# A change to a kernel

A Trainium2 kernel in Tile for eight cores. Each change is traced through the code before it is run; then its result is given, and at the end why.

## The inputs

From the reference program:

~~~python
kernel_name = 'mk_rec_standalone_d1_rec_r8_756f7b'
_drawn_inputs = setup_float32
def setup_float32(seed: int=0):
    np.random.seed(seed)
    _w = jnp.asarray
    def _rec_inputs():
        import jax
        import jax.numpy as jnp
        _rk = jax.random.key(0)
        r_x = -7.10856e-05 + 0.999911 * jax.random.normal(jax.random.fold_in(_rk, 1), (512, 512, 64), jnp.float32)
        return r_x
    r_x = _rec_inputs()
    def _L0_rec_setup():
        import jax, jax.numpy as jnp
        import numpy as np
        B, DIM, C = (256, 512, 64)
        INTER = DIM // 4
        EPS = 1e-05
        key = jax.random.key(0)
        ks = jax.random.split(key, 14)
        def n(k, shape, scale=0.05):
            return jax.random.normal(k, shape, dtype=jnp.float32) * scale
        return {'x': jax.random.normal(ks[0], (B, DIM, C), dtype=jnp.float32), 'W1': n(ks[1], (C, INTER, DIM)), 'b1': n(ks[2], (C, INTER)), 'g1': 1.0 + n(ks[3], (C, INTER)), 'be1': n(ks[4], (C, INTER)), 'm1': n(ks[5], (C, INTER)), 'v1': jax.random.uniform(ks[6], (C, INTER), dtype=jnp.float32, minval=0.5, maxval=1.5), 'W2': n(ks[7], (C, DIM, INTER)), 'b2': n(ks[8], (C, DIM)), 'g2': 1.0 + n(ks[9], (C, DIM)), 'be2': n(ks[10], (C, DIM)), 'm2': n(ks[11], (C, DIM)), 'v2': jax.random.uniform(ks[12], (C, DIM), dtype=jnp.float32, minval=0.5, maxval=1.5)}
    _L0_rec_all = _L0_rec_setup()
    _L0_rec_in = {k: v for k, v in _L0_rec_all.items() if k in ('W1', 'b1', 'g1', 'be1', 'm1', 'v1', 'W2', 'b2', 'g2', 'be2', 'm2', 'v2')}
    del _L0_rec_all
    return {'r_x': r_x, 'L0_rec_W1': _L0_rec_in['W1'], 'L0_rec_b1': _L0_rec_in['b1'], 'L0_rec_g1': _L0_rec_in['g1'], 'L0_rec_be1': _L0_rec_in['be1'], 'L0_rec_m1': _L0_rec_in['m1'], 'L0_rec_v1': _L0_rec_in['v1'], 'L0_rec_W2': _L0_rec_in['W2'], 'L0_rec_b2': _L0_rec_in['b2'], 'L0_rec_g2': _L0_rec_in['g2'], 'L0_rec_be2': _L0_rec_in['be2'], 'L0_rec_m2': _L0_rec_in['m2'], 'L0_rec_v2': _L0_rec_in['v2']}
def setup_float32(seed=0):
    import zlib
    import numpy as np
    out = dict(_drawn_inputs(seed))
    spreads = {}
    factors = {'L0_rec_b1': 5.659,
     'L0_rec_g1': 4.965,
     'L0_rec_be1': 5.899,
     'L0_rec_m1': 5.697,
     'L0_rec_g2': 200.0,
     'L0_rec_be2': 24.268,
     'L0_rec_v2': 21.836}
    for name, (base, spread) in spreads.items():
        noise = np.random.default_rng([zlib.crc32(name.encode()), seed]).standard_normal(out[name].shape)
        drawn = base * np.exp(spread * noise) if base else spread * noise
        out[name] = jnp.asarray(drawn.astype(out[name].dtype))
    for name, factor in factors.items():
        out[name] = (out[name] * factor).astype(out[name].dtype)
    return out
def setup_inputs():
    return {k: jnp.asarray(v).astype(jnp.bfloat16) for k, v in setup_float32(0).items()}
~~~

## The kernel

This version passes the check below.

~~~python
from contextlib import ExitStack
from concourse import bass, mybir
from concourse.kernels.custom_comms.operand import get_peer_info
from concourse.libnrt import ArmIdentity
from concourse.masks import make_identity
BF = mybir.dt.bfloat16
F32 = mybir.dt.float32
ACT = mybir.ActivationFunctionType
ALU = mybir.AluOpType
EPS = 1e-5
AXES = ("core_a", "core_b", "hbm")
def input_shard_spec():
    spec = {"r_x": (None, None, AXES)}
    for n in ("W1", "W2"):
        spec["L0_rec_" + n] = (AXES, None, None)
    for n in ("b1", "g1", "be1", "m1", "v1", "b2", "g2", "be2", "m2", "v2"):
        spec["L0_rec_" + n] = (AXES, None)
    return spec
def kernel(tc, ins, outs):
    nc = tc.nc
    ET = mybir.EngineType
    x = ins["r_x"]
    p = {k[len("L0_rec_"):]: v for k, v in ins.items() if k != "r_x"}
    out = outs[0]
    NC = 8
    NJ = 4
    NQ = 4
    NSLOT = 5
    NCH = NJ * NQ
    arms = [ArmIdentity(k, n=128) for k in range(128)]
    by_logical = {a.logical: a for a in arms}
    def credit_table():
        rows = []
        for a in arms:
            row, used = [], 0
            if a.logical % 8 == 0:
                for r in (4, 5, 6, 7, 1, 2, 3):
                    to = by_logical[a.logical + r]
                    free = get_peer_info(a.pa, to.pa).peer_dma_mask & ~used
                    bit = free & -free
                    used |= bit
                    row.append((int(to), bit.bit_length() - 1))
            rows.append(tuple(row))
        return tuple(rows)
    table = credit_table()
    with ExitStack() as es:
        const = es.enter_context(tc.tile_pool(name="const", bufs=1))
        raw = es.enter_context(tc.tile_pool(name="raw", bufs=4))
        work = es.enter_context(tc.tile_pool(name="work", bufs=2))
        ypool = es.enter_context(tc.tile_pool(name="ypool", bufs=5))
        opool = es.enter_context(tc.tile_pool(name="opool", bufs=4))
        tp = es.enter_context(tc.psum_pool(name="tp", bufs=3))
        hp = es.enter_context(tc.psum_pool(name="hp", bufs=2))
        yp = es.enter_context(tc.psum_pool(name="yp", bufs=3))
        recv = [const.tile([128, 7, 128, 8], BF, name=f"recv{s}") for s in range(NSLOT)]
        xn = [raw.tile([128, 512, NC], BF, name="x0", tag="raw")]
        W1n = raw.tile([128, NC, 512], BF, name="W1n", tag="raw")
        W2n = raw.tile([128, NQ, NC, 128], BF, name="W2n", tag="raw")
        prm = const.tile([40, 5, 128], BF, name="prm")
        ident = const.tile([128, 128], BF, name="ident")
        w1v = p["W1"][:, :, :].rearrange("c i d -> i c d")
        w2v = p["W2"][:, :, :].rearrange("c (q d) i -> d q c i", d=128)
        def load_w1(c0):
            nc.sync.dma_start(out=W1n[:, c0:c0 + 2, :], in_=w1v[:, c0:c0 + 2, :])
        def load_w2(q):
            nc.sync.dma_start(out=W2n[:, q, :, :], in_=w2v[:, q, :, :])
        def load_p(eng, nm, layer):
            n = ("v", "g", "b", "m", "be").index(nm)
            if layer == 1:
                eng.dma_start(out=prm[32:40, n, :], in_=p[nm + "1"][:, :])
            else:
                eng.dma_start(
                    out=prm[0:32, n, :], in_=p[nm + "2"][:, :].flatten().rearrange("(r e) -> r e", e=128)
                )
        identf = const.tile([128, 128], F32, name="identf")
        sel = const.tile([64, NQ, 128], BF, name="sel")
        mask = const.tile([64, NC], BF, name="mask")
        selc = const.tile([64, NQ], BF, name="selc")
        epsc = const.tile([40, 1], F32, name="epsc")
        st = const.tile([40, 2, 128], F32, name="st")
        sq = const.tile([40, 128], F32, name="sq")
        tmp = const.tile([40, 128], F32, name="tmpf")
        rs = const.tile([40, 128], F32, name="rs")
        hilo = const.tile([64, 128], BF, name="hilo")
        t2 = const.tile([64, NC, 128], BF, name="t2")
        stT = const.tile([128, 2, 40], F32, name="stT")
        W1T = const.tile([128, NC, 4, 128], BF, name="W1T")
        W2T = const.tile([128, NQ, NC, 128], BF, name="W2T")
        warm = const.tile([128, 512], BF, name="warm")
        def w1_pair(c0, act=False):
            t = tp.tile([128, 2, 4, 128], BF, name="w1t", tag="tp")
            for c in range(2):
                for k in range(4):
                    nc.tensor.transpose(t[:, c, k, :], W1n[:, c0 + c, k * 128:(k + 1) * 128], ident[:])
            if act:
                nc.scalar.copy(W1T[:, c0:c0 + 2, :, :], t[:])
            else:
                nc.vector.tensor_copy(W1T[:, c0:c0 + 2, :, :], t[:])
        def w2_scale(q):
            s = stT[:, 0, 0:32].rearrange("p (c q) -> p q c", q=NQ)[:, q, :]
            nc.vector.tensor_tensor(
                W2n[:, q, :, :], W2n[:, q, :, :], s[:, :, None].to_broadcast([128, NC, 128]), op=ALU.mult
            )
        def w2_turn(q, act=False):
            t = tp.tile([128, NC, 128], BF, name="w2t", tag="tp")
            for c in range(NC):
                nc.tensor.transpose(t[:, c, :], W2n[:, q, c, :], ident[:])
            if act:
                nc.scalar.copy(W2T[:, q, :, :], t[:])
            else:
                nc.vector.tensor_copy(W2T[:, q, :, :], t[:])
        def x_part(j, xT, c0, k0, act=False):
            t = tp.tile([128, 4, 2, 128], BF, name="xt", tag="tp")
            for c in range(4):
                for k in range(2):
                    d = slice((k0 + k) * 128, (k0 + k + 1) * 128)
                    nc.tensor.transpose(t[:, c, k, :], xn[j][:, d, c0 + c], ident[:])
            if act:
                nc.scalar.copy(xT[:, :, k0:k0 + 2, :], t[:])
            else:
                nc.vector.tensor_copy(xT[:, :, k0:k0 + 2, :], t[:])
        def hidden_mm(xT, c0):
            ph = hp.tile([128, 2, 128], F32, name="ph", tag="h")
            for c in range(2):
                for k in range(4):
                    nc.tensor.matmul(
                        ph[:, c, :], W1T[:, c0 + c, k, :], xT[:, c0 % 4 + c, k, :], start=(k == 0), stop=(k == 3)
                    )
            return ph
        def hidden_act(ph, hT, c0):
            for c in range(2):
                cc = 32 + c0 + c
                nc.scalar.activation(
                    hT[:, c0 + c, :], ph[:, c, :], ACT.Relu,
                    bias=stT[:, 1, cc:cc + 1], scale=stT[:, 0, cc:cc + 1],
                )
        def second_mm(hT, q, c0):
            py = yp.tile([128, 4, 128], F32, name="py", tag="y")
            for c in range(4):
                nc.tensor.matmul(py[:, c, :], hT[:, c0 + c, :], W2T[:, q, c0 + c, :], start=(c == 0), stop=False)
            nc.tensor.matmul(py[:], sel[:, q, :], t2[:, c0:c0 + 4, :], start=False, stop=True)
            return py
        def second_act(py, y, q, c0):
            d = slice(q % 2 * 128, q % 2 * 128 + 128)
            nc.scalar.activation(y[:, d, c0:c0 + 4].rearrange("p d c -> p c d"), py[:], ACT.Sigmoid)
        def second(hT, y, q):
            for c0 in (0, 4):
                second_act(second_mm(hT, q, c0), y, q, c0)
        for j in range(1, NJ):
            xn.append(raw.tile([128, 512, NC], BF, name=f"x{j}", tag="raw"))
        def load_x(eng, j, parts=1):
            n = 512 // parts
            for i in range(parts):
                eng.dma_start(
                    out=xn[j][:, i * n:(i + 1) * n, :], in_=x[j * 128:(j + 1) * 128, i * n:(i + 1) * n, :]
                )
        ys = {}
        def new_y(j, h):
            ys[j, h] = ypool.tile([128, 256, NC], BF, name="y", tag="y")
            return ys[j, h]
        cc = es.enter_context(
            tc.collective(
                replica_groups=[list(range(8))], shared_outs=[r[:] for r in recv], sems=NCH + 3 + NSLOT
            )
        )
        got, credits = cc.sems[:NCH + 3], cc.sems[NCH + 3:]
        def inc_total(arm, base):
            return sum(
                get_peer_info(by_logical[base + r].pa, arm.pa).peer_dma_mask.bit_count() for r in range(1, 8)
            )
        def send(k, d0, nd, sem, loads=()):
            j, q = divmod(k, NQ)
            s = k % NSLOT
            for arm in tc.SwitchCoreId([ET.Pool], n=128):
                rank = arm.logical % 8
                base = arm.logical - rank
                if rank == 0:
                    if k == 0 and d0 == 0:
                        cc.wait_entry_barrier(synchronizes=[recv[0][:]])
                    if k >= NSLOT:
                        cc.wait_inc(credits[s], 1, block_collective=True)
                    cc.wait_inc(sem, inc_total(arm, base), acquire=[recv[s][:, :, d0:d0 + nd, :]])
                else:
                    if k >= NSLOT:
                        cc.wait_inc(credits[s], 1, acquire=[recv[s][:]], block_collective=True)
                    to = by_logical[base].pa
                    info = get_peer_info(arm.pa, to)
                    dy = q % 2 * 128 + d0
                    cc.remote_dma(
                        recv[s][:, rank - 1, d0:d0 + nd, :].rearrange("p d c -> p (d c)"),
                        ys[j, q // 2][:, dy:dy + nd, :].rearrange("p d c -> p (d c)"),
                        remote_sem=sem, pid=to.pnc, routing_id=to.rid,
                        dma_engine_mask=info.peer_dma_mask,
                    )
                    for i in loads:
                        load_x(nc.gpsimd, i, 4)
        def assemble(k, d0, nd):
            j, q = divmod(k, NQ)
            s = k % NSLOT
            with tc.If(pid == 0):
                dy = q % 2 * 128 + d0
                o = opool.tile([128, 64, 64], BF, name="o", tag="o")
                nc.vector.tensor_copy(o[:, 0:nd, 0:8], ys[j, q // 2][:, dy:dy + nd, :])
                nc.vector.tensor_copy(
                    o[:, 0:nd, 8:64].rearrange("p d (r c) -> p r d c", c=8), recv[s][:, :, d0:d0 + nd, :]
                )
                dq = q * 128 + d0
                nc.sync.dma_start(out=out[j * 128:(j + 1) * 128, dq:dq + nd, :], in_=o[:, 0:nd, :])
        def block(j):
            hT = work.tile([128, NC, 128], BF, name="hT", tag="hT")
            y = None
            for c0 in (0, 4):
                xT = work.tile([128, 4, 4, 128], BF, name="xT", tag="xT")
                x_part(j, xT, c0, 0)
                x_part(j, xT, c0, 2)
                for c in (c0, c0 + 2):
                    hidden_act(hidden_mm(xT, c), hT, c)
                yield
            for h in range(2):
                y = new_y(j, h)
                second(hT, y, 2 * h)
                second(hT, y, 2 * h + 1)
                yield
        xT = [work.tile([128, 4, 4, 128], BF, name="xT", tag="xT") for _ in range(2)]
        hT = work.tile([128, NC, 128], BF, name="hT", tag="hT")
        y0 = new_y(0, 0)
        with tc.manual_schedule():
            nc.sync.dma_start(out=xn[0][:, 0:128, :], in_=x[0:128, 0:128, :])
            load_p(nc.scalar, "v", 2)
            nc.sync.dma_start(out=xn[0][:, 128:256, :], in_=x[0:128, 128:256, :])
            load_p(nc.scalar, "v", 1)
            nc.scalar.preload_act_table(ACT.Sqrt)
            for nm in ("g", "b", "m"):
                load_p(nc.scalar, nm, 2)
            make_identity(nc, ident[:])
            for nm, layer in (("g", 1), ("b", 1), ("m", 1), ("be", 1), ("be", 2)):
                load_p(nc.gpsimd, nm, layer)
            nc.sync.dma_start(out=xn[0][:, 256:512, :], in_=x[0:128, 256:512, :])
            load_w1(0)
            load_w1(2)
            load_w2(0)
            load_w1(4)
            load_w1(6)
            for q in range(1, NQ):
                load_w2(q)
            load_x(nc.sync, 1)
            nc.vector.memset(warm[:], 0.0)
            nc.vector.memset(epsc[:], EPS)
            pid = nc.partition_id(engines=[ET.SP, ET.DVE])
            nc.vector.tensor_copy(identf[:], ident[:])
            nc.vector.tensor_reduce(
                mask[:], ident[0:64, 0:64].rearrange("r (n c q) -> r c n q", n=2, q=NQ),
                axis=mybir.AxisListType.XY, op=ALU.max,
            )
            nc.vector.tensor_reduce(
                selc[:], ident[0:64, 0:64].rearrange("r (c q) -> r q c", q=NQ),
                axis=mybir.AxisListType.X, op=ALU.max,
            )
            nc.vector.tensor_copy(sel[:], selc[:, :, None].to_broadcast([64, NQ, 128]))
            wp = yp.tile([128, 512], F32, name="wp", tag="y")
            def warm_up(n):
                for _ in range(n):
                    nc.tensor.matmul(wp[:], warm[:, 0:128], warm[:], start=True, stop=True)
            warm_up(8)
            nc.scalar.activation(sq[:], prm[:, 0, :], ACT.Sqrt, bias=epsc[:])
            nc.scalar.preload_act_table(ACT.Sigmoid)
            nc.vector.reciprocal(rs[:], sq[:])
            x_part(0, xT[0], 0, 0)
            x_part(0, xT[1], 4, 0, act=True)
            x_part(0, xT[0], 0, 2)
            x_part(0, xT[1], 4, 2, act=True)
            l1 = slice(32, 40)
            l2 = slice(0, 32)
            nc.vector.tensor_tensor(st[:, 0, :], rs[:], prm[:, 1, :], op=ALU.mult)
            w1_pair(0)
            w1_pair(2, act=True)
            nc.vector.tensor_tensor(tmp[l1, :], prm[l1, 2, :], prm[l1, 3, :], op=ALU.subtract)
            nc.vector.tensor_tensor(tmp[l1, :], tmp[l1, :], st[l1, 0, :], op=ALU.mult)
            nc.vector.tensor_tensor(st[l1, 1, :], tmp[l1, :], prm[l1, 4, :], op=ALU.add)
            pst = yp.tile([128, 2, 40], F32, name="pst", tag="y")
            nc.tensor.transpose(pst[:, 0, :], st[:, 0, :], identf[0:40, 0:40])
            nc.tensor.transpose(pst[:, 1, 32:40], st[l1, 1, :], identf[l1, l1])
            nc.vector.tensor_copy(stT[:, 0, :], pst[:, 0, :])
            nc.vector.tensor_copy(stT[:, 1, 32:40], pst[:, 1, 32:40])
            nc.gpsimd.tensor_tensor(tmp[l2, :], prm[l2, 2, :], prm[l2, 3, :], op=ALU.subtract)
            nc.gpsimd.tensor_tensor(tmp[l2, :], tmp[l2, :], st[l2, 0, :], op=ALU.mult)
            nc.gpsimd.tensor_tensor(tmp[l2, :], tmp[l2, :], prm[l2, 4, :], op=ALU.add)
            nc.gpsimd.tensor_copy(hilo[0:32, :], tmp[l2, :])
            nc.gpsimd.tensor_tensor(hilo[32:64, :], tmp[l2, :], hilo[0:32, :], op=ALU.subtract)
            for c0 in (0, 4):
                nc.gpsimd.tensor_tensor(
                    t2[:, c0:c0 + 4, :], hilo[:, None, :].to_broadcast([64, 4, 128]),
                    mask[:, c0:c0 + 4, None].to_broadcast([64, 4, 128]), op=ALU.mult,
                )
            hidden_act(hidden_mm(xT[0], 0), hT, 0)
            hidden_act(hidden_mm(xT[0], 2), hT, 2)
            w2_scale(0)
            w1_pair(4)
            hidden_act(hidden_mm(xT[1], 4), hT, 4)
            w1_pair(6)
            w2_turn(0)
            hidden_act(hidden_mm(xT[1], 6), hT, 6)
            second(hT, y0, 0)
            send(0, 0, 32, got[NCH])
            send(0, 32, 32, got[NCH + 1])
            send(0, 64, 64, got[0])
            with tc.If(pid == 0):
                load_x(nc.sync, 2)
            w2_scale(1)
            w2_turn(1)
            second(hT, y0, 1)
            send(1, 0, 64, got[NCH + 2])
            send(1, 64, 64, got[1], loads=[2])
            w2_scale(2)
            assemble(0, 0, 32)
            y1 = new_y(0, 1)
            w2_turn(2)
            second(hT, y1, 2)
            send(2, 0, 128, got[2], loads=[3])
            assemble(0, 32, 32)
            w2_scale(3)
            assemble(0, 64, 64)
            w2_turn(3)
            second(hT, y1, 3)
            send(3, 0, 128, got[3])
            steps = block(1)
            for k in range(1, NCH):
                j = k // NQ
                if k % NQ == 0 and j + 1 < NJ:
                    steps = block(j + 1)
                if k >= NQ:
                    send(k, 0, 128, got[k])
                if k < NCH - NSLOT + 1:
                    s = (k - 1) % NSLOT
                    cc.remote_sem_update_broadcast(credits[s], signals=table, release=[recv[s][:]])
                assemble(k, 0, 64)
                assemble(k, 64, 64)
                if k == 2:
                    with tc.If(pid == 0):
                        load_x(nc.sync, 3)
                if j + 1 < NJ:
                    next(steps)
                if k == 3:
                    next(steps)
~~~

## The check

Each version is built for the chip and then run in the instruction-level simulator with its race detector on. The run must end, and the outputs must be finite and agree with the reference within bounds. A version can fail by a data race, a semaphore race, a deadlock, NaN or inf, wrong values, a read of memory that it has not written, or a refusal by the build. The simulator fills memory that was never written with NaN and refuses most reads of bytes that still belong to an earlier tile. Tile gives a tile its slot at its first write; tiles of one tag take their slots in the order in which the code first writes them, while other ready work may be reordered; a deadlock over slots is found when the kernel is built.

## Change 1, to the kernel above

~~~diff
--- before.py
+++ after.py
@@ -55,15 +55,15 @@
         recv = [const.tile([128, 7, 128, 8], BF, name=f"recv{s}") for s in range(NSLOT)]
         xn = [raw.tile([128, 512, NC], BF, name="x0", tag="raw")]
         W1n = raw.tile([128, NC, 512], BF, name="W1n", tag="raw")
-        W2n = raw.tile([128, NQ, NC, 128], BF, name="W2n", tag="raw")
+        W2n = raw.tile([128, 2, NC, 2, 128], BF, name="W2n", tag="raw")
         prm = const.tile([40, 5, 128], BF, name="prm")
         ident = const.tile([128, 128], BF, name="ident")
         w1v = p["W1"][:, :, :].rearrange("c i d -> i c d")
-        w2v = p["W2"][:, :, :].rearrange("c (q d) i -> d q c i", d=128)
+        w2v = p["W2"][:, :, :].rearrange("c (h p e) i -> h p c (e i)", h=2, e=2)
         def load_w1(c0):
             nc.sync.dma_start(out=W1n[:, c0:c0 + 2, :], in_=w1v[:, c0:c0 + 2, :])
-        def load_w2(q):
-            nc.sync.dma_start(out=W2n[:, q, :, :], in_=w2v[:, q, :, :])
+        def load_w2(h):
+            nc.sync.dma_start(out=W2n[:, h, :, :, :].rearrange("p c e i -> p c (e i)"), in_=w2v[h, :, :, :])
         def load_p(eng, nm, layer):
             n = ("v", "g", "b", "m", "be").index(nm)
             if layer == 1:
@@ -83,7 +83,8 @@
         rs = const.tile([40, 128], F32, name="rs")
         hilo = const.tile([64, 128], BF, name="hilo")
         t2 = const.tile([64, NC, 128], BF, name="t2")
-        stT = const.tile([128, 2, 40], F32, name="stT")
+        stT = const.tile([128, 2, 8], F32, name="stT")
+        s2T = const.tile([128, NC, 2, 2], F32, name="s2T")
         W1T = const.tile([128, NC, 4, 128], BF, name="W1T")
         W2T = const.tile([128, NQ, NC, 128], BF, name="W2T")
         warm = const.tile([128, 512], BF, name="warm")
@@ -96,19 +97,24 @@
                 nc.scalar.copy(W1T[:, c0:c0 + 2, :, :], t[:])
             else:
                 nc.vector.tensor_copy(W1T[:, c0:c0 + 2, :, :], t[:])
-        def w2_scale(q):
-            s = stT[:, 0, 0:32].rearrange("p (c q) -> p q c", q=NQ)[:, q, :]
+        def w2_scale(h, c0):
+            w = W2n[:, h, c0:c0 + 4, :, :]
             nc.vector.tensor_tensor(
-                W2n[:, q, :, :], W2n[:, q, :, :], s[:, :, None].to_broadcast([128, NC, 128]), op=ALU.mult
-            )
-        def w2_turn(q, act=False):
-            t = tp.tile([128, NC, 128], BF, name="w2t", tag="tp")
-            for c in range(NC):
-                nc.tensor.transpose(t[:, c, :], W2n[:, q, c, :], ident[:])
+                w, w, s2T[:, c0:c0 + 4, h, :, None].to_broadcast([128, 4, 2, 128]), op=ALU.mult
+            )
+        def w2_turn(q, c0, act=False):
+            t = tp.tile([128, 4, 64, 2], BF, name="w2t", tag="tp")
+            p0 = q % 2 * 64
+            for c in range(4):
+                for e in range(2):
+                    nc.tensor.transpose(
+                        t[:, c, :, e], W2n[p0:p0 + 64, q // 2, c0 + c, e, :], ident[p0:p0 + 64, p0:p0 + 64]
+                    )
+            o = W2T[:, q, c0:c0 + 4, :].rearrange("i c (p e) -> i c p e", e=2)
             if act:
-                nc.scalar.copy(W2T[:, q, :, :], t[:])
+                nc.scalar.copy(o, t[:])
             else:
-                nc.vector.tensor_copy(W2T[:, q, :, :], t[:])
+                nc.vector.tensor_copy(o, t[:])
         def x_part(j, xT, c0, k0, act=False):
             t = tp.tile([128, 4, 2, 128], BF, name="xt", tag="tp")
             for c in range(4):
@@ -129,7 +135,7 @@
             return ph
         def hidden_act(ph, hT, c0):
             for c in range(2):
-                cc = 32 + c0 + c
+                cc = c0 + c
                 nc.scalar.activation(
                     hT[:, c0 + c, :], ph[:, c, :], ACT.Relu,
                     bias=stT[:, 1, cc:cc + 1], scale=stT[:, 0, cc:cc + 1],
@@ -241,8 +247,7 @@
             load_w2(0)
             load_w1(4)
             load_w1(6)
-            for q in range(1, NQ):
-                load_w2(q)
+            load_w2(1)
             load_x(nc.sync, 1)
             nc.vector.memset(warm[:], 0.0)
             nc.vector.memset(epsc[:], EPS)
@@ -273,15 +278,25 @@
             l2 = slice(0, 32)
             nc.vector.tensor_tensor(st[:, 0, :], rs[:], prm[:, 1, :], op=ALU.mult)
             w1_pair(0)
+            pst = yp.tile([128, 2, 40], F32, name="pst", tag="y")
+            for e in range(2):
+                for par in range(2):
+                    nc.tensor.transpose(
+                        pst[par * 64:par * 64 + 64, e, 0:32], st[l2, 0, e::2], identf[l2, l2]
+                    )
+            nc.tensor.transpose(pst[:, 0, 32:40], st[l1, 0, :], identf[l1, l1])
             w1_pair(2, act=True)
+            for par in range(2):
+                pp = slice(par * 64, par * 64 + 64)
+                nc.vector.tensor_copy(
+                    s2T[pp, :, :, :],
+                    pst[pp, :, 0:32].rearrange("p e (c h r) -> p r c h e", h=2, r=2)[:, par, :, :, :],
+                )
+            nc.vector.tensor_copy(stT[:, 0, :], pst[:, 0, 32:40])
             nc.vector.tensor_tensor(tmp[l1, :], prm[l1, 2, :], prm[l1, 3, :], op=ALU.subtract)
             nc.vector.tensor_tensor(tmp[l1, :], tmp[l1, :], st[l1, 0, :], op=ALU.mult)
+            w2_scale(0, 0)
             nc.vector.tensor_tensor(st[l1, 1, :], tmp[l1, :], prm[l1, 4, :], op=ALU.add)
-            pst = yp.tile([128, 2, 40], F32, name="pst", tag="y")
-            nc.tensor.transpose(pst[:, 0, :], st[:, 0, :], identf[0:40, 0:40])
-            nc.tensor.transpose(pst[:, 1, 32:40], st[l1, 1, :], identf[l1, l1])
-            nc.vector.tensor_copy(stT[:, 0, :], pst[:, 0, :])
-            nc.vector.tensor_copy(stT[:, 1, 32:40], pst[:, 1, 32:40])
             nc.gpsimd.tensor_tensor(tmp[l2, :], prm[l2, 2, :], prm[l2, 3, :], op=ALU.subtract)
             nc.gpsimd.tensor_tensor(tmp[l2, :], tmp[l2, :], st[l2, 0, :], op=ALU.mult)
             nc.gpsimd.tensor_tensor(tmp[l2, :], tmp[l2, :], prm[l2, 4, :], op=ALU.add)
@@ -292,35 +307,46 @@
                     t2[:, c0:c0 + 4, :], hilo[:, None, :].to_broadcast([64, 4, 128]),
                     mask[:, c0:c0 + 4, None].to_broadcast([64, 4, 128]), op=ALU.mult,
                 )
-            hidden_act(hidden_mm(xT[0], 0), hT, 0)
-            hidden_act(hidden_mm(xT[0], 2), hT, 2)
-            w2_scale(0)
+            ph0 = hidden_mm(xT[0], 0)
+            ph1 = hidden_mm(xT[0], 2)
+            nc.tensor.transpose(pst[:, 1, 32:40], st[l1, 1, :], identf[l1, l1])
+            nc.vector.tensor_copy(stT[:, 1, :], pst[:, 1, 32:40])
+            hidden_act(ph0, hT, 0)
+            hidden_act(ph1, hT, 2)
             w1_pair(4)
+            w2_turn(0, 0)
+            w1_pair(6)
+            w2_scale(0, 4)
             hidden_act(hidden_mm(xT[1], 4), hT, 4)
-            w1_pair(6)
-            w2_turn(0)
+            py0 = second_mm(hT, 0, 0)
             hidden_act(hidden_mm(xT[1], 6), hT, 6)
-            second(hT, y0, 0)
+            w2_turn(0, 4)
+            py1 = second_mm(hT, 0, 4)
+            second_act(py0, y0, 0, 0)
+            second_act(py1, y0, 0, 4)
             send(0, 0, 32, got[NCH])
             send(0, 32, 32, got[NCH + 1])
             send(0, 64, 64, got[0])
             with tc.If(pid == 0):
                 load_x(nc.sync, 2)
-            w2_scale(1)
-            w2_turn(1)
+                load_x(nc.sync, 3)
+            w2_turn(1, 0)
+            w2_turn(1, 4)
             second(hT, y0, 1)
             send(1, 0, 64, got[NCH + 2])
             send(1, 64, 64, got[1], loads=[2])
-            w2_scale(2)
+            w2_scale(1, 0)
             assemble(0, 0, 32)
             y1 = new_y(0, 1)
-            w2_turn(2)
+            w2_scale(1, 4)
+            w2_turn(2, 0)
+            w2_turn(2, 4)
+            assemble(0, 32, 32)
+            w2_turn(3, 0)
+            w2_turn(3, 4)
             second(hT, y1, 2)
             send(2, 0, 128, got[2], loads=[3])
-            assemble(0, 32, 32)
-            w2_scale(3)
             assemble(0, 64, 64)
-            w2_turn(3)
             second(hT, y1, 3)
             send(3, 0, 128, got[3])
             steps = block(1)
@@ -335,9 +361,6 @@
                     cc.remote_sem_update_broadcast(credits[s], signals=table, release=[recv[s][:]])
                 assemble(k, 0, 64)
                 assemble(k, 64, 64)
-                if k == 2:
-                    with tc.If(pid == 0):
-                        load_x(nc.sync, 3)
                 if j + 1 < NJ:
                     next(steps)
                 if k == 3:
~~~

### Trace

1. The hunks in order:
- `W2n` becomes `[128, 2, NC, 2, 128]` (tag raw), with a new `w2v` view and two loads instead of four.
- `stT` shrinks to `[128, 2, 8]`, and `s2T [128, NC, 2, 2]` F32 is new.
- `w2_scale(h, c0)` works on half the channels.
- `w2_turn(q, c0)` transposes 64 partitions into `t[:, c, :, e]` (tag tp).
- `hidden_act` indexes `cc = c0 + c`.
- `pst` (tag y) is allocated earlier, gets four 32-row transposes and one 8-row transpose, and receives the bias transpose later.
- The first-block order changes, with `ph0`, `ph1`, `py0`, `py1` held open.
- rank 0's `load_x(nc.sync, 3)` moves from k == 2 to beside the load of x2.

2. W2 layout. In `"c (h p e) i -> h p c (e i)"`, 512 = 2·128·2, so d = 256h + 2p + e. The pair (e i) has strides 128 and 1 and merges into a run of 256. The destination `W2n[:, h, ...]` is [128, 8, 256], matching the source. `W2n` holds 2·8·2·128 = 4096 elements per partition, as before, so the raw slot is unchanged. Output block q = d // 128 = 2h + p // 64, and `p0 = q % 2 * 64` with `q // 2` selects exactly that. Indices agree.

3. Scales. `prm[0:32]` has row r = 4c + q and column d mod 128. Since d mod 128 = 2(p mod 64) + e, `st[l2, 0, e::2]` is [32, 64], and its transpose puts p mod 64 on 64 partitions. The copy splits 32 columns as `(c h r)` and takes r = par, giving [64, 8, 2, 2] for `s2T[pp]`. For partition 70, c = 3, h = 1, e = 0: r = 1, row 15, column 12, so d = 256 + 140 = 396 = 3·128 + 12. Correct. `stT[:, 0, :]` takes columns 32..39, and `cc` runs 0..7. Every byte of `s2T` is written before `w2_scale(0, 0)` in program order.

4. Scale before turn. `w2_scale(0, 0)` precedes `w2_turn(0, 0)`, `w2_scale(0, 4)` precedes `w2_turn(0, 4)`, and both precede q = 1, which also uses h = 0. `w2_scale(1, 0)` and `(1, 4)` precede q = 2 and 3. The broadcast operand is [128, 4, 2, 1] expanded over 128, in SBUF. This closes.

5. Could the slots deadlock? Tag y has three: `wp`, `pst`, `py0`; `py1` reuses that of `wp`, whose last use was the warm-up. `pst` ends at the copy to `stT[:, 1, :]`, before `hidden_act(ph0...)`. Tag h holds `ph0` and `ph1` in two slots, and the next `hidden_mm` only needs the activation of `ph0`, which waits on a transpose issued earlier on TensorE. No cycle. For raw, the first writes are x0, W1n, W2n, x1, x2, x3; x3 needs a slot after x2 takes that of x0. `w1_pair(6)` is the last reader of W1n and is written before the moved load. The Pool load of x3 comes later on other ranks, as it does for x2. This closes.

6. The transposes into `pst`. The lines are `pst[par * 64:par * 64 + 64, e, 0:32], st[l2, 0, e::2], identf[l2, l2]` four times, then at once `pst[:, 0, 32:40], st[l1, 0, :], identf[l1, l1]`. `pst` is 2·40·4 = 320 bytes, one bank. The first four contract over partitions 0..31, which is row tile 0. The fifth contracts over partitions 32..39, which is row tile 32. Its output covers partitions 0..127, so all four quadrants of the bank, including those of the e = 1, par = 1 transpose just before it.

7. Does anything order the fourth and fifth? No instruction of another engine lies between them, and both are TensorE instructions. They write disjoint columns, so no read or overwritten byte links them. The Trainium skill's page on PSUM says that different row tiles may not access the same bank at the same time, that software must keep them apart, and that two such writes of one tiling mode into one bank and quadrant raise a collision. Tile gives two TensorE instructions queue order only, and that is stated to be insufficient across row tiles.

8. Did the earlier code have the same shape? It transposed `st[:, 0, :]`, partitions 0..39, which spans row groups 0 and 1; the following transpose from `l1` sits on row group 1. Those two share rows of the array, so they cannot run side by side as separate tiles. The new split into 0..31 and 32..39 makes the row groups disjoint, which, in one tiling mode, is exactly what allows overlap. The suspicion stands. The later `pst[:, 1, 32:40]` transpose follows full-array matmuls of `hidden_mm`, and Tile orders it against the VectorE reads, so it adds nothing.

9. The bf16 turn. `nc.tensor.transpose(t[:, c, :, e], ...)` writes 64 elements at a step of two 2-byte elements. The Trainium skill's page on PSUM says a 2-byte transpose writes slots in pairs as one word, the second slot taking the other half of the first's word. So for e = 0, elements meant for 0 and 2 land at 0 and 1, and the word at element 2 is not written. For e = 1, the pair meant for 1 and 3 goes to word 0 again. Half the words stay unwritten, and the copy into `W2T` reads them. Whether the simulator follows this pairing or the build tests for it is not in the printed lines. It is a second fault, and later in time than step 6.

10. Row tiles within `w2_turn`: all eight transposes of one `t` share the same 64 rows, and q = 0 and q = 1 use separate tiles of tag tp, hence separate banks. A reused slot waits for its copy. No collision there.

11. Weighing. Layout, scales, slots and the moved load hold. Two faults remain: adjacent writes of row tiles 0 and 32 into the one bank of `pst`, and the stepped bf16 transpose outputs. The first comes earlier in the run and occurs on every schedule, since the order is manual and the two are neighbours. The forecast is a PSUM bank conflict reported as a race; a refusal or misplaced values from the stepped output is the next likeliest.

Verdict before the run: it fails with a data race (chance of passing: 17 in 100).

### Result

The version failed with a data race.

~~~text
concourse.bass_interp.WorkerRaceCondition: Worker process crashed during simulation: 1 (exit code 1), 2 (exit code 1), 3 (exit code 1), 4 (exit code 1), 5 (exit code 1), 6 (exit code 1), 7 (exit code 1), 8 (exit code 1)
Worker 1 raised bass_rust.PsumBankConflict: PSUM bank conflict (core 0): PE WRITE(pst_254) and the earlier PE WRITE(pst_254) both use PSUM bank 7, partitions 0-31, and nothing orders them: the earlier instruction is PE instruction #99 and engine PE is only synchronized with PE instructions through #64. PSUM collision: two Tensor Engine matmuls from different row tiles (stationary operands at SBUF partitions 0 and 32, tiling mode 32x128) write the same PSUM bank quadrant (partitions 0-63 and 0-127) without ordering. The PE array runs different row tiles of one tiling mode concurrently; on trn2  [cut]
Prior Instruction I-257 :  PE Matmult out=[dt.float32@pst_254_set+40:[[80, 64], [1, 32]]] in=[dt.float32@identf_128_set:[[128, 32], [1, 32]], dt.float32@st_133_set+1:[[256, 32], [2, 64]]] start_tensor_calc=True stop_tensor_calc=True is_transpose=True tile_size=(32, 64) tile_position=(0, 0)  layer=timed_kernel
Current Instruction I-259 :  PE Matmult out=[dt.float32@pst_254_set+32:[[80, 128], [1, 8]]] in=[dt.float32@identf_128_set+4128:[[128, 8], [1, 8]], dt.float32@st_133_set+8192:[[256, 8], [1, 128]]] start_tensor_calc=True stop_tensor_calc=True is_transpose=True tile_size=(32, 128) tile_position=(32, 0)  update:S[PE_88]+=5 layer=timed_kernel
Prior Instruction Traceback:
File "kernel.py", line 284, in kernel
nc.tensor.transpose(
Current Instruction Traceback:
File "kernel.py", line 287, in kernel
nc.tenso
~~~

## Trying a fix

Step 6 found this fault: the Prior Instruction I-257 is its e = 1, par = 1 transpose from row tile 0, and the Current Instruction I-259 its l1 transpose from row tile 32. Both write pst_254, bank 7. The patch also mends step 9's stepped bf16 outputs.

~~~diff
--- before.py
+++ after.py
@@ -104,12 +104,12 @@
             )
         def w2_turn(q, c0, act=False):
-            t = tp.tile([128, 4, 64, 2], BF, name="w2t", tag="tp")
+            t = tp.tile([128, 4, 2, 64], BF, name="w2t", tag="tp")
             p0 = q % 2 * 64
             for c in range(4):
                 for e in range(2):
                     nc.tensor.transpose(
-                        t[:, c, :, e], W2n[p0:p0 + 64, q // 2, c0 + c, e, :], ident[p0:p0 + 64, p0:p0 + 64]
+                        t[:, c, e, :], W2n[p0:p0 + 64, q // 2, c0 + c, e, :], ident[p0:p0 + 64, p0:p0 + 64]
                     )
-            o = W2T[:, q, c0:c0 + 4, :].rearrange("i c (p e) -> i c p e", e=2)
+            o = W2T[:, q, c0:c0 + 4, :].rearrange("i c (p e) -> i c e p", e=2)
             if act:
                 nc.scalar.copy(o, t[:])
@@ -285,5 +285,6 @@
                         pst[par * 64:par * 64 + 64, e, 0:32], st[l2, 0, e::2], identf[l2, l2]
                     )
-            nc.tensor.transpose(pst[:, 0, 32:40], st[l1, 0, :], identf[l1, l1])
+            ps1 = yp.tile([128, 2, 8], F32, name="ps1", tag="y")
+            nc.tensor.transpose(ps1[:, 0, :], st[l1, 0, :], identf[l1, l1])
             w1_pair(2, act=True)
             for par in range(2):
@@ -293,5 +294,5 @@
                     pst[pp, :, 0:32].rearrange("p e (c h r) -> p r c h e", h=2, r=2)[:, par, :, :, :],
                 )
-            nc.vector.tensor_copy(stT[:, 0, :], pst[:, 0, 32:40])
+            nc.vector.tensor_copy(stT[:, 0, :], ps1[:, 0, :])
             nc.vector.tensor_tensor(tmp[l1, :], prm[l1, 2, :], prm[l1, 3, :], op=ALU.subtract)
             nc.vector.tensor_tensor(tmp[l1, :], tmp[l1, :], st[l1, 0, :], op=ALU.mult)
@@ -310,6 +311,6 @@
             ph0 = hidden_mm(xT[0], 0)
             ph1 = hidden_mm(xT[0], 2)
-            nc.tensor.transpose(pst[:, 1, 32:40], st[l1, 1, :], identf[l1, l1])
-            nc.vector.tensor_copy(stT[:, 1, :], pst[:, 1, 32:40])
+            nc.tensor.transpose(ps1[:, 1, :], st[l1, 1, :], identf[l1, l1])
+            nc.vector.tensor_copy(stT[:, 1, :], ps1[:, 1, :])
             hidden_act(ph0, hT, 0)
             hidden_act(ph1, hT, 2)
~~~

Each row tile now has its own PSUM tile. Tag y has three slots: wp, pst and the new tile fill them; py0 and py1 follow wp and pst, whose uses end earlier, so no cycle forms and the eight banks stay eight. The bf16 transposes write even runs of 64 at step one, and the copy interleaves e. What remains is an unseen later fault, such as an ordering or the moved load. A pass is likelier than not. Chance of passing: 77 in 100.

The patched version was refused by the build.

~~~text
(Matmult: I-256)Source Kernel "test_kernel:timed_kernel"File "kernel.py",line 284 [INTERNAL_ERROR] [NCC_IBIR151] PSUM partition on transpose matrix multiplication outputs must be 0, got partition 64 instead! - Please open a support ticket at https:/issues/new. You may also be able to obtain more information using the 'XLA_IR_DEBUG' and 'XLA_HLO_DEBUG' environment variables.
~~~

### A second try, on top of the first

The run reported no PSUM conflict; a build rule shows instead, so the first try is not confirmed in the simulator. The message names I-256 at line 284, a transpose output at PSUM partition 64, where 0 is required. That line is change 1's `pst[par * 64:par * 64 + 64, e, 0:32]`: par = 1 starts at 64, for both e. The layout needs the 64 columns of `st[l2, 0, e::2]` on partitions 0 to 63 and again on 64 to 127. A repair can double them before the transpose. Two VectorE copies put them twice into an SBUF tile, split by e; one 128-column transpose per e then starts at partition 0. The transposes in `w2_turn`, `x_part`, `w1_pair` and those of `st[l1, ...]` already output from partition 0.

~~~diff
--- before.py
+++ after.py
@@ -280,9 +280,11 @@
             w1_pair(0)
             pst = yp.tile([128, 2, 40], F32, name="pst", tag="y")
+            std = const.tile([32, 2, 128], F32, name="std")
+            for par in range(2):
+                nc.vector.tensor_copy(
+                    std[:, :, par * 64:par * 64 + 64], st[l2, 0, :].rearrange("r (p e) -> r e p", e=2)
+                )
             for e in range(2):
-                for par in range(2):
-                    nc.tensor.transpose(
-                        pst[par * 64:par * 64 + 64, e, 0:32], st[l2, 0, e::2], identf[l2, l2]
-                    )
+                nc.tensor.transpose(pst[:, e, 0:32], std[:, e, :], identf[l2, l2])
             ps1 = yp.tile([128, 2, 8], F32, name="ps1", tag="y")
             nc.tensor.transpose(ps1[:, 0, :], st[l1, 0, :], identf[l1, l1])
~~~

Partition 64·par + p of `pst` again receives column 2p + e, so the copies into `s2T` stay right. Every transpose output starts at partition 0, and row tiles 0 and 32 keep separate PSUM tiles. The new tile takes 1024 bytes per partition, which raises a total near 196000 to about 197000, under 208 KiB. Both copies follow the write of `st` on VectorE. A further build rule or a race not yet reached remains the risk. Chance of passing: 80 in 100.

The patched version passed the check.

The patched version passed, so both the bank conflict and the refused output partition are gone; it was not run on a chip. The patch cures both at the cost of a 1024-byte SBUF tile, two VectorE copies and one more tag y tile. The `w2t` hunks were not tested alone. The first try's "e = 1, par = 1" is false: I-257 has offset 40 and starts at partition 0, so it is e = 1, par = 0.

## Why change 1 failed

The rule comes from the first message and from the Trainium skill's PSUM page: different row tiles of one tiling mode may not write one bank quadrant unordered. Both transposes are on PE with no other engine between them, so only queue order holds, and it does not cover row tiles. Two live PSUM tiles never share a bank, so a second tile of tag y cures the collision.

A chip would be harmed by such a pair: the PSUM page measured two unordered TensorE writes from different row tiles as error 1004 at four or more fp32 columns per matmul, and these transposes write 32 and 8. Change 1 as written would not get that far, because its par = 1 transposes are refused by the build.

The runs showed a second fault. By the build's message, a transpose must write its output from PSUM partition 0, and the par = 1 transposes started at 64. In the kernel before the change, one transpose spanned rows 0 to 39 and wrote from partition 0, so neither fault arose there.

The trace in hindsight. The forecast was right about the first failure, by the right cause; steps 6 and 7 decided it. Step 6 is true as written. It points at the par = 1 transpose, while the reported prior write is the par = 0 one. The par = 1 write breaks the same row-tile rule. No step saw that its output at partition 64 would be refused; that fault showed only once the conflict was gone. Step 11's "Two faults remain" is therefore false: its list lacks this one.

Step 9's second fault, the stepped `t[:, c, :, e]`, was not reached by the first run. The patched version does not have it: it writes `t[:, c, e, :]`, contiguous runs of 64. How the simulator treats the stepped output stays open, and so does whether the build would refuse it, since the line refused later stood in the failing version too. Reaching the simulator bears out step 5's finding of no slot deadlock, and the patched version shows none either, with one more tile of tag y.

To carry over. When one transpose over several 32-row groups is split by source partitions, check whether the pieces still write the same quadrant of one PSUM bank: pieces at different row tiles of one tiling mode that do need separate banks, a wait or an explicit drain, because PE queue order does not separate them. Check too that each piece's output starts at PSUM partition 0.
